# A change to a kernel

A Trainium2 kernel in raw Bass. Each change is traced through the code before it is run; then its result is given, and at the end why.

## The inputs

From the reference program:

~~~python
kernel_name = 'mk_xattn_ffn_d2_seqx_r8_8733a9'
~~~

The reference program's inputs, by name, type and shape:

~~~text
x: float32 [8, 128, 128]
ctx_1024: float32 [8, 128, 128]
L0_xattn_wqg: float32 [128]
L0_xattn_bqg: float32 [128]
L0_xattn_wkg: float32 [128]
L0_xattn_bkg: float32 [128]
L0_xattn_wvg: float32 [128]
L0_xattn_bvg: float32 [128]
L0_xattn_wql: float32 [128]
L0_xattn_bql: float32 [128]
L0_xattn_wkl: float32 [128]
L0_xattn_bkl: float32 [128]
L0_xattn_wvl: float32 [128]
L0_xattn_bvl: float32 [128]
L0_xattn_wp: float32 [128]
L0_xattn_bp: float32 [128]
L0_ffn_sim_matrix: float32 [128, 16]
L0_ffn_gates: float32 [16]
L0_ffn_q_proj: float32 [16, 128, 64]
L0_ffn_k_proj: float32 [16, 128, 64]
L0_ffn_v_proj: float32 [16, 128, 64]
L0_ffn_o_proj: float32 [16, 64, 128]
L1_xattn_Wk: float32 [128, 128]
L1_xattn_bk: float32 [128]
L1_xattn_Wq: float32 [128, 128]
L1_xattn_bq: float32 [128]
L1_xattn_Wc: float32 [128, 128]
L1_xattn_bc: float32 [128]
L1_ffn_Wg: float32 [128, 8]
L1_ffn_W1: float32 [8, 128, 176]
L1_ffn_W2: float32 [8, 128, 176]
L1_ffn_W3: float32 [8, 176, 128]
L1_ffn_Ws1: float32 [128, 352]
L1_ffn_Ws2: float32 [128, 352]
L1_ffn_Ws3: float32 [352, 128]
~~~

## The kernel

This version passes the check below. Parts that the changes do not touch are left out, as marked.

~~~python
import math
from contextlib import ExitStack
import concourse.bass as bass
from concourse import mybir
F32 = mybir.dt.float32
F32R = mybir.dt.float32r
BF16 = mybir.dt.bfloat16
I32 = mybir.dt.int32
U32 = mybir.dt.uint32
ALU = mybir.AluOpType
ACT = mybir.ActivationFunctionType
AX = mybir.AxisListType
NB = 8
T = 128
C = 128
H0, D0 = 4, 32
E0, HD = 16, 64
H1, D1 = 16, 8
E1, HID = 8, 176
HS = 2 * HID
HALF = NB // 2
EPS = 1e-5
NEG = -1e30
RUP = HS + E1 * HID
NSHARED = HS // 128
NROUTED = E1 * HID // 128
NCH = NSHARED + NROUTED + 1
S0_SCALE = C ** -0.5
A_SCALE = HD ** -0.5
S1_SCALE = D1 ** -0.5
Q3 = 4 * NB + 3
NU = 2 * NB
F4 = Q3 + 20
W4 = 14
LAST = F4 + 2 * NCH + 4
ON_POOL = 2 * NCH - 2
WQG, BQG, WQL, BQL, WVG, BVG, WVL, BVL, WP = range(9)
R_BP, R_BC, R_BK, R_BQ = range(4)
def bc(ap, axis, n):
    a = ap.unsqueeze(axis)
    shape = list(a.shape)
    shape[axis] = n
    return a.to_broadcast(shape)
def build(nc, x_d, ctx_d, ctxT_d, cols_d, rows_d, kv_d, wattn_d, wqkv_d, wo_d, wa_d, wb_d, wdn_d, wg_d, out_d):
    starts, ends = {}, {}
    with ExitStack() as ctx:
        def sb(name, shape, dt=F32):
            t = ctx.enter_context(nc.sbuf_tensor(name, shape, dt))
            ends[name] = nc.sbuf_base
            starts[name] = nc.sbuf_base - math.prod(shape[1:]) * mybir.dt.size(dt)
            return t
        def over(name, shape, dt, under, skip=0):
            at = starts[under] + skip
            assert at + math.prod(shape[1:]) * mybir.dt.size(dt) <= ends[under]
            return nc.alloc_sbuf_tensor_at(name, shape, dt, offset=at)
        def sem(name):
            return ctx.enter_context(nc.semaphore(name))
# ... lines 58 to 73 left out
        ident = sb("ident", [128, 128])
# ... lines 75 to 108 left out
        best = sb("best", [T, HALF, 8])
        where = sb("where", [T, HALF, 8], U32)
        wheref = sb("wheref", [T, HALF, 2])
        gin = sb("gin", [T, NB, E0])
        gex = sb("gex", [T, NB, E0])
        rw = sb("rw", [T, NB, E0])
        parts = sb("parts", [T, 2, 128], BF16)
        partsT = sb("partsT", [128, 2, T], BF16)
        rwT = sb("rwT", [HALF * E0, 2, T])
        wparts = sb("wparts", [T, NB, 128], BF16)
        wT = sb("wT", [128, NB * T], BF16)
        hm = sb("hm", [C, 2, E0, T])
        qk = sb("qk", [T, 2, 2 * HD])
        v2 = sb("v2", [T, 2, 2, HD])
        qkT = sb("qkT", [HD, 2, 2, T])
        s2 = sb("s2", [T, 2, T])
        mx2 = sb("mx2", [T, NB])
        nmx2 = sb("nmx2", [T, NB])
        den2 = sb("den2", [T, NB])
        rden2 = sb("rden2", [T, NB])
# ... lines 129 to 146 left out
        yq = sb("yq", [T, H1, D1])
        yT = sb("yT", [C, 2, T])
        vT = exT[:, 0, :, :].rearrange("p a n -> p (a n)").rearrange("p (v n) -> p v n", v=2)
        bd = exT[:, 1, :, :].rearrange("p a n -> p (a n)").rearrange("p (f v i n) -> p f v i n", f=2, v=2, i=HALF)
        early = mixT[:, :, :].rearrange("p r t -> p (r t)")
        sc = early[:, 0:512].rearrange("p (f v i e) -> p f v i e", f=2, v=2, i=HALF)
        sc2 = early[:, 512:1024].rearrange("p (f v i e) -> p f v i e", f=2, v=2, i=HALF)
        ff = hm[:, :, :, :].rearrange("p a e t -> p (a e t)").rearrange("p (k n) -> p k n", n=4 * T)
        gated, hid = ff[:, 0:2, :], ff[:, 2:4, :]
        outT = xna[:, :, :].rearrange("p b c -> p (b c)").rearrange("p (h n) -> p h n", h=2)
        x4hi = over("x4hi", [C, NB * T], F32R, "wqkv")
        x4lo = over("x4lo", [C, NB * T], F32R, "wqkv", 4 * NB * T)
        walo = over("walo", [C, RUP], F32R, "wa")
        wblo = over("wblo", [C, RUP], F32R, "wb")
        wdlo = over("wdlo", [128, NCH, C], F32R, "wdn")
        wahi = over("wahi", [C, RUP], F32R, "ksp")
        wbhi = over("wbhi", [C, RUP], F32R, "ksp", 4 * RUP)
        wdhi = sb("wdhi", [128, NCH, C], F32R)
        hparts = qs[:, :, :, :].rearrange("p b g t -> p (b g t)").rearrange("p (k n) -> p k n", n=4 * T)
# ... lines 166 to 168 left out
        rw_d = nc.dram_tensor("rw_rows", (NB * E0, T), F32, kind="Internal").ap()
        psum = ctx.enter_context(nc.psum_tensor("psum", [128, 8, 512], F32))
        PB = [psum[:, i, :] for i in (0, 4, 1, 5, 2, 6, 7, 3)]
# ... lines 172 to 212 left out
        yT_ready = sem("yT_ready"); c_ready = sem("c_ready"); x3_stats = sem("x3_stats")
        xn4_ready = sem("xn4_ready"); xn4T_ps = sem("xn4T_ps"); xn4T_ready = sem("xn4T_ready")
        rt_ps = sem("rt_ps"); rt_used = sem("rt_used"); rin_ready = sem("rin_ready"); rex_ready = sem("rex_ready")
        wparts_ready = sem("wparts_ready"); wT_ps = sem("wT_ps"); wT_ready = sem("wT_ready")
        up_ready = sem("up_ready"); gated_ready = sem("gated_ready"); prod_ready = sem("prod_ready")
        hid_ready = sem("hid_ready"); hhi_ready = sem("hhi_ready"); hlo_ready = sem("hlo_ready")
        x4hi_ready = sem("x4hi_ready"); x4lo_ready = sem("x4lo_ready")
        whi_ready = sem("whi_ready"); wlo_ready = sem("wlo_ready"); down_done = sem("down_done")
        out_ready = sem("out_ready"); stored = sem("stored")
        def bs(hf):
            return slice(HALF * hf, HALF * hf + HALF)
        def head_rows(h):
            return slice(D0 * h, D0 * h + D0)
        def chunk_rows(ch):
            return min(128, RUP - 128 * ch)
        def is_routed(k):
            return NSHARED <= k % NCH < NSHARED + NROUTED
        def n_routed(k):
            return NROUTED * (k // NCH) + min(max(k % NCH + 1 - NSHARED, 0), NROUTED)
        def routed_chunk(r):
            return (r - 1) // NROUTED * NCH + NSHARED + (r - 1) % NROUTED
        def rwm_of(b):
            return 0 if b in (1, 3, 5) else 1
        def rwm_turn(b):
            return (1, 1, 2, 2, 3, 3, 4, 5)[b]
        def tail(hf):
            return Q3 + 2 * (HALF * hf + HALF - 1) + 10
        def quarter(j):
            return slice(32 * j, 32 * j + 32)
        def score_bank(j):
            return 2 * (j % 2)
        def turned_score_bank(j):
            return 4 + 3 * (j % 2)
        def key_bank(hf):
            return 0 if hf else 5
        def turned_key_bank(b):
            return (6, 7, 7, 3, 7, 3, 7, 3)[b]
        def keys_of(hf):
            return slice(HALF * H1 * hf, HALF * H1 * hf + HALF * H1)
        def query_bank(b):
            return 7 if b < HALF else 6
        def router_bank(hf):
            return 5 if hf else 6
        def weights_in(hf):
            return tail(hf) + 6 + 3 * hf
        def b_read(eng, k):
            if is_routed(k):
                eng.wait_ge(prod_ready, n_routed(k))
            else:
                eng.wait_ge(hid_ready, k + 1)
        block = ctx.enter_context(nc.Block())
        @block.sync
        def _(sp):
            sp.dma_start(xr[:, bs(0), :], x_d[:, bs(0), :]).then_inc(ld_x[0], 16)
            sp.dma_start(cx[:, bs(0), :], ctx_d[:, bs(0), :]).then_inc(ld_ctx[0], 16)
            sp.dma_start(xr[:, bs(1), :], x_d[:, bs(1), :]).then_inc(ld_x[1], 16)
            sp.dma_start(cx[:, bs(1), :], ctx_d[:, bs(1), :]).then_inc(ld_ctx[1], 16)
            sp.dma_start(rowv[:, :], rows_d.partition_broadcast(128)).then_inc(ld_vec, 16)
            sp.dma_start(cxT[:, :], ctxT_d).then_inc(ld_ctxT, 16)
            sp.dma_start(wattn[:, :, :], wattn_d).then_inc(ld_attn, 16)
            sp.dma_start(wqkv[:, :, :], wqkv_d).then_inc(ld_qkv, 16)
            sp.dma_start(wo[:, :, :], wo_d).then_inc(ld_o, 16)
            sp.dma_start(wa[:, :], wa_d).then_inc(ld_up, 16)
            sp.dma_start(wb[:, :], wb_d).then_inc(ld_up, 16)
            sp.dma_start(wg[:, :], wg_d).then_inc(ld_up, 16)
            full = RUP // 128
            sp.dma_start(wdn[:, 0:full, :], wdn_d[0:full * 128, :].rearrange("(k p) c -> p k c", p=128)).then_inc(ld_dn, 16)
            sp.dma_start(wdn[0:RUP - full * 128, full, :], wdn_d[full * 128:RUP, :]).then_inc(ld_dn, 16)
            def store_rw(hf):
                rows_of = slice(HALF * E0 * hf, HALF * E0 * hf + HALF * E0)
                sp.wait_ge(rwT_ready, hf + 1)
                sp.dma_start(rw_d[rows_of, :], rwT[:, hf, :]).then_inc(rw_stored, 16)
                sp.wait_ge(rw_stored, 16 * (hf + 1))
            def load_rwb(b):
                if b < HALF:
                    sp.wait_ge(att_ready, 2)
                else:
                    sp.wait_ge(hm_ready, 4 * (b - 1))
                sp.dma_start(rwb[b % 2].rearrange("p e t -> p (e t)"),
                             rw_d[E0 * b:E0 * b + E0, :].rearrange("e t -> (e t)").partition_broadcast(128)).then_inc(ld_rwb[b % 2], 16)
            def load_rwm(b):
                if b >= 2:
                    sp.wait_ge(mix_ready, b if b == NB - 1 else b - 1)
                for j in range(2):
                    sp.dma_start(rwm[rwm_of(b)][HD * j:HD * j + HD, :, :],
                                 rw_d[E0 * b:E0 * b + E0, :].rearrange("(r j) t -> j r t", j=2)[j, :, :].partition_broadcast(HD)).then_inc(ld_rwm[rwm_of(b)], 16)
            store_rw(0)
            load_rwb(2)
            load_rwb(3)
            load_rwm(0)
            load_rwm(1)
            store_rw(1)
            for b in range(HALF, NB):
                load_rwb(b)
                load_rwm(b - 2)
            load_rwm(NB - 2)
            load_rwm(NB - 1)
            for hf in range(2):
                sp.wait_ge(out_ready, hf + 1)
                sp.dma_start(out_d[:, 512 * hf:512 * hf + 512], outT[:, hf, :]).then_inc(stored, 16)
            sp.wait_ge(stored, 32)
        @block.gpsimd
        def _(pool):
            steps = [0]
            def link(ins):
                steps[0] += 1
                ins.then_inc(pool_step, 1)
                pool.wait_ge(pool_step, steps[0])
            link(nc.gpsimd.memset(ident[:, :], 0.0))
            nc.gpsimd.affine_select(out=ident[:, :], in_=ident[:, :], compare_op=ALU.not_equal, fill=1.0, base=0,
# ... lines 323 to 325 left out
            def power(dst, src, signal):
                nc.gpsimd.tensor_tensor(dst, src, m16[:, 0:src.shape[1]], ALU.pow).then_inc(signal, 1)
            def rstd_of(n, k, b0, b1):
                pool.wait_ge(ve_ready, n)
                power(rstd[:, k, b0:b1], ve[:, k, b0:b1], rstd_ready)
# ... lines 331 to 340 left out
            for hf in range(2):
                rstd_of(3 + hf, 1, HALF * hf, HALF * hf + HALF)
                pool.wait_ge(hn_ready, hf + 1)
                power(rhn[:, bs(hf)], hn[:, bs(hf)], rhn_ready)
            nc.gpsimd.memset(wparts[:, :, :], 0.0).then_inc(zeroed, 1)
            nc.gpsimd.memset(msp[:, :, :], 0.0).then_inc(zeroed, 1)
            link(nc.gpsimd.memset(vm[:, :, :, :], 0.0))
            link(nc.gpsimd.memset(vm[:, :, :, D1:D1 + 1], 1.0))
            def fill_vm(b):
                if b >= 2:
                    pool.wait_ge(pv_done, b - 1)
                nc.gpsimd.tensor_copy(vm[:, b % 2, :, 0:D1], cx[:, b, :].rearrange("p (h i) -> p h i", i=D1)).then_inc(vm_ready, 1)
            def add_bc(b):
                pool.wait_ge(xn3_ready, b + 1)
                nc.gpsimd.tensor_tensor(xr[:, b, :], xr[:, b, :], rows[:, R_BC, :], ALU.add).then_inc(xbc_ready, 1)
            pool.wait_ge(ld_ctx[0], 16)
            pool.wait_ge(ld_ctx[1], 16)
            def low_part(dst, src, hi):
                return nc.gpsimd.tensor_tensor(dst, src, hi.bitcast(F32), ALU.subtract)
            def split_weights(ch):
                n = chunk_rows(ch)
                c = slice(128 * ch, 128 * ch + n)
                pool.wait_ge(whi_ready, ch + 1)
                low_part(walo[:, c], wa[:, c], wahi[:, c])
                low_part(wblo[:, c], wb[:, c], wbhi[:, c])
                low_part(wdlo[0:n, ch, :], wdn[0:n, ch, :], wdhi[0:n, ch, :]).then_inc(wlo_ready, 1)
            for b in range(NB):
                rstd_of(5 + b, 2, b, b + 1)
# ... lines 369 to 374 left out
            def split_x4(hf):
                cols4 = slice(512 * hf, 512 * hf + 512)
                pool.wait_ge(x4hi_ready, hf + 1)
                low_part(x4lo[:, cols4], xn4T[:, cols4], x4hi[:, cols4]).then_inc(x4lo_ready, 1)
            def split_hidden(k):
                n = chunk_rows(k % NCH)
                pool.wait_ge(hhi_ready, k + 1)
                if k >= 3:
                    pool.wait_ge(down_done, k - 2)
                low_part(hlo[0:n, k % 3, :], hid[0:n, k % 2, :], hhi[0:n, k % 3, :]).then_inc(hlo_ready, 1)
            for s in range(Q3, LAST):
                for b in range(NB):
# ... lines 387 to 396 left out
        def _(act):
            act.dma_start(colsim[:, :], cols_d).then_inc(ld_vec, 16)
            for h in range(H0):
                act.dma_start(kv[head_rows(h), :, :].rearrange("p v e -> p (v e)"), kv_d[h, :].partition_broadcast(D0)).then_inc(ld_vec, 16)
            act.wait_ge(ld_vec, 16 * 6)
            nc.scalar.activation(sgate[:, :], gates[:, :], ACT.Exp, scale=-1.0).then_inc(egate_ready, 1)
            def scaled_values(v, w, b):
                act.wait_ge(ld_ctxT, 16)
                nc.scalar.activation(vT[:, v, :], cxT[:, :], ACT.Identity, bias=cols[:, b:b + 1],
                                     scale=cols[:, w:w + 1]).then_inc(vT_ready, 1)
            def exp_channels(hf):
                act.wait_ge(sc_ready, hf + 1)
                nc.scalar.activation(sc2[:, hf, :, :, :], sc[:, hf, :, :, :], ACT.Exp, scale=S0_SCALE).then_inc(sce_ready, 1)
            def take_xn2T(hf):
                act.wait_ge(xn2T_ps, hf + 1)
                nc.scalar.activation(xn2T[:, bs(hf), :].rearrange("p b t -> p (b t)"), PB[6 + hf][:, :], ACT.Copy).then_inc(xn2T_ready, 1)
            def gate_exp(hf):
                act.wait_ge(gin_ready, hf + 1)
                nc.scalar.activation(gex[:, 0:HALF, :], gin[:, 0:HALF, :], ACT.Exp).then_inc(gex_ready, 1)
            def take_rwT(hf):
                act.wait_ge(rwT_ps, hf + 1)
                nc.scalar.activation(rwT[:, hf, :], PB[7 if hf else 2][0:HALF * E0, 0:T], ACT.Copy).then_inc(rwT_ready, 1)
            def high_keys(hf):
                act.wait_ge(kp_ready, hf + 1)
                nc.scalar.activation(ksp[:, keys_of(hf), 0:4:2, :].bitcast(F32R), bc(PB[key_bank(hf)][:, :].rearrange("p (h d) -> p h d", d=D1), 2, 2),
                                     ACT.Copy).then_inc(khi_ready, 1)
            def repeat_low_keys(hf):
                act.wait_ge(klo_ready, hf + 1)
                nc.scalar.activation(ksp[:, keys_of(hf), 3, :], ksp[:, keys_of(hf), 1, :], ACT.Copy).then_inc(ksp_ready, 1)
            def take_ks(b):
                act.wait_ge(ksT_ps, b + 1)
                nc.scalar.activation(ks[:, b, :, :].rearrange("p g t -> p (g t)"), PB[turned_key_bank(b)][:, :], ACT.Copy).then_inc(ks_ready, 1)
# ... lines 429 to 446 left out
            act.wait_ge(partsT_ps, 1)
            nc.scalar.activation(partsT[:, :, :].rearrange("p b t -> p (b t)"), PB[1][:, 0:T].bitcast(BF16), ACT.Copy).then_inc(partsT_ready, 1)
            def wide_marks():
                nc.scalar.activation(selw[:, :, :], bc(part8[:, :], 2, HID), ACT.Copy).then_inc(c_sel, 1)
                nc.scalar.activation(sel4[:, :, :], bc(part4[:, :], 2, 128), ACT.Copy).then_inc(c_sel, 1)
            def take_qkv(b):
                act.wait_ge(qkv_done, 4 * b + 4)
                if b >= 2:
                    act.wait_ge(aT_ps, b - 1)
                bank = PB[0 if b % 2 == 0 else 2]
                nc.scalar.activation(qk[:, b % 2, :], bank[:, 0:2 * HD], ACT.Copy)
                nc.scalar.activation(v2[:, b % 2, :, :], bc(bank[:, 2 * HD:3 * HD], 1, 2), ACT.Copy).then_inc(qk_ready, 1)
            def take_qkT(b):
                act.wait_ge(qkT_ps, b + 1)
                if b >= 2:
                    act.wait_ge(s2_ps, b - 1)
                nc.scalar.activation(qkT[:, b % 2, :, :].rearrange("p a t -> p (a t)"), PB[1][0:HD, 0:2 * T], ACT.Copy).then_inc(qkT_ready, 1)
            def exp2(b):
                act.wait_ge(s2_ready, b + 1)
                act.wait_ge(nmx_ready, b + 1)
                if b >= 2:
                    act.wait_ge(pT2_ps, b - 1)
                nc.scalar.activation(pn[:, b % 2, :], s2[:, b % 2, :], ACT.Exp, bias=nmx2[:, b:b + 1], scale=A_SCALE,
                                     accum_out=den2[:, b:b + 1]).then_inc(p2_ready, 1)
            def take_pT(b):
                act.wait_ge(pT2_ps, b + 1)
                if b >= 2:
                    act.wait_ge(aT_ps, b - 1)
                nc.scalar.activation(pT2[:, b % 2, :], PB[3][:, 0:T], ACT.Copy).then_inc(pT2_ready, 1)
            def take_aT(b):
                act.wait_ge(aT_ps, b + 1)
                if b >= 2:
                    act.wait_ge(mix_ready, b - 1)
                nc.scalar.activation(aT[:, b % 2, :], PB[3][:, 0:T], ACT.Copy).then_inc(aT_ready, 1)
            def take_xn3T(b):
                act.wait_ge(xn3T_ps, b + 1)
                if b >= 1:
                    act.wait_ge(qp_ready, b)
                nc.scalar.activation(xn3T[:, :], PB[query_bank(b)][:, 0:T], ACT.Copy).then_inc(xn3T_ready, 1)
            def take_qs(b):
                act.wait_ge(qsT_ps, b + 1)
                if b >= HALF:
                    act.wait_ge(mix_ready, NB - 2 if b < 6 else NB)
                nc.scalar.activation(qs[:, b, :, :].rearrange("p g t -> p (g t)"), PB[query_bank(b)][:, :], ACT.Copy).then_inc(qs_ready, 1)
            def exp3(h):
                b, p = h // 2, h % 2
                act.wait_ge(sT_ready, h + 1)
                if h == 0:
                    act.wait_ge(hm_ready, 4 * NB)
                if b >= 2:
                    act.wait_ge(pv_done, b - 1)
                nc.scalar.activation(exT[:, b % 2, 2 * p:2 * p + 2, :], turned_pair, ACT.Exp).then_inc(ex_ready, 1)
            def take_mT(b):
                act.wait_ge(mT_ps, b + 1)
                if b >= 2:
                    act.wait_ge(sT_ready, 2 * (b - 1))
                nc.scalar.activation(mT[:, b % 2, :], PB[1][:, 0:T], ACT.Copy).then_inc(mT_ready, 1)
            def take_y(b):
                act.wait_ge(pv_done, b + 1)
                if b >= 1:
                    act.wait_ge(z_ps, b)
                nc.scalar.activation(ysb[:, :, :].rearrange("p g t -> p (g t)"), PB[3][:, :], ACT.Copy).then_inc(y_ready, 1)
            def take_yT(b):
                act.wait_ge(yT_ps, b + 1)
                if b >= 2:
                    act.wait_ge(c_ready, b - 1)
                nc.scalar.activation(yT[:, b % 2, :], PB[1][:, T:2 * T], ACT.Copy).then_inc(yT_ready, 1)
            def take_x3(b):
                act.wait_ge(x3_stats, b + 1)
                nc.scalar.activation(xr[:, b, :], PB[5][:, 0:C], ACT.Copy).then_inc(x3_ready, 1)
            def take_xn4T(hf):
                act.wait_ge(xn4T_ps, hf + 1)
                nc.scalar.activation(xn4T[:, 512 * hf:512 * hf + 512], PB[router_bank(hf)][:, :], ACT.Copy).then_inc(xn4T_ready, 1)
                act.wait_ge(xn4T_ready, hf + 1)
                nc.scalar.activation(x4hi[:, 512 * hf:512 * hf + 512], xn4T[:, 512 * hf:512 * hf + 512], ACT.Copy).then_inc(x4hi_ready, 1)
            def high_weights(ch):
                n = chunk_rows(ch)
                c = slice(128 * ch, 128 * ch + n)
# ... lines 525 to 529 left out
                nc.scalar.activation(wbhi[:, c], wb[:, c], ACT.Copy)
                nc.scalar.activation(wdhi[0:n, ch, :], wdn[0:n, ch, :], ACT.Copy).then_inc(whi_ready, 1)
            def high_hidden(k):
                n = chunk_rows(k % NCH)
                act.wait_ge(hid_ready, k + 1)
                if k >= 3:
                    act.wait_ge(down_done, k - 2)
                nc.scalar.activation(hhi[0:n, k % 3, :], hid[0:n, k % 2, :], ACT.Copy).then_inc(hhi_ready, 1)
            def router_exp(hf):
                act.wait_ge(rin_ready, hf + 1)
                nc.scalar.activation(gex[:, 0:HALF, 0:E1], gin[:, 0:HALF, 0:E1], ACT.Exp).then_inc(rex_ready, 1)
            def take_wT(hf):
                act.wait_ge(wT_ps, hf + 1)
                nc.scalar.activation(wT[:, 512 * hf:512 * hf + 512], PB[router_bank(hf)][:, 0:256].bitcast(BF16), ACT.Copy).then_inc(wT_ready, 1)
            def silu(k):
                act.wait_ge(up_ready, k + 1)
                if k >= 2:
                    b_read(act, k - 2)
                n = chunk_rows(k % NCH)
                nc.scalar.activation(gated[0:n, k % 2, :], PB[0 if k % 2 == 0 else 2][0:n, :], ACT.Silu).then_inc(gated_ready, 1)
            def result(hf):
                act.wait_ge(down_done, NCH * (hf + 1))
                nc.scalar.activation(outT[:, hf, :], PB[5 if hf else 6][:, :], ACT.Copy).then_inc(out_ready, 1)
            for s in range(LAST):
                if s - F4 in (NCH + 3, 2 * NCH + 3):
# ... lines 555 to 605 left out
        def _(dve):
            steps = [0]
            def link(ins):
                steps[0] += 1
                ins.then_inc(dve_step, 1)
                dve.wait_ge(dve_step, steps[0])
            V = nc.vector
            def stats(k, b0, b1):
                for b in range(b0, b1):
                    ins = V.bn_stats(st[:, k, b, :], xr[:, b, :])
                link(ins)
                spread_of(k, b0, b1)
            def spread_of(k, b0, b1):
                for b in range(b0, b1):
                    ins = V.bn_aggr(mv[:, k, b, :], st[:, k, b, :])
                link(ins)
                V.tensor_scalar(ve[:, k, b0:b1], mv[:, k, b0:b1, 1], EPS, None, ALU.add).then_inc(ve_ready, 1)
            def normalise(dst, k, b0, b1, n, signal):
                dve.wait_ge(rstd_ready, n)
                for b in range(b0, b1):
                    ins = V.tensor_scalar(dst[:, b, :], xr[:, b, :], mv[:, k, b, 0:1], rstd[:, k, b:b + 1],
                                          ALU.subtract, ALU.mult)
                ins.then_inc(signal, 1)
            def eight_best(e):
                for i in range(HALF):
                    ins = V.max(best[:, i, :], lg[:, i, 0:e])
                link(ins)
            def places(e):
                for i in range(HALF):
                    ins = V.max_index(where[:, i, :], best[:, i, :], lg[:, i, 0:e])
                link(ins)
                link(V.tensor_copy(wheref[:, :, :], where[:, :, 0:2]))
            def two_best(e):
                a, b = f1[:, 0:HALF, 0:e], f2[:, 0:HALF, 0:e]
                V.tensor_tensor(a, bc(wheref[:, :, 0], 2, e), bc(order[:, 0:e], 1, HALF), ALU.is_equal)
                link(V.tensor_tensor(b, bc(wheref[:, :, 1], 2, e), bc(order[:, 0:e], 1, HALF), ALU.is_equal))
                link(V.tensor_tensor(a, a, b, ALU.add))
            def weigh(e, n, mask, p):
                link(V.tensor_tensor(p, gex[:, 0:n, 0:e], mask, ALU.mult))
                link(V.tensor_reduce(gv[:, 4, 0:n], p, AX.X, ALU.add))
                link(V.reciprocal(gv[:, 5, 0:n], gv[:, 4, 0:n]))
                return V.tensor_tensor(p, p, bc(gv[:, 5, 0:n], 2, e), ALU.mult)
            def three_parts(p, into, signal):
                n, e = p.shape[1], p.shape[2]
                left = ga[:, 0:n, 0:e]
                link(V.tensor_copy(into[0], p))
                link(V.tensor_tensor(left, p, into[0], ALU.subtract))
                link(V.tensor_copy(into[1], left))
                link(V.tensor_tensor(left, left, into[1], ALU.subtract))
                V.tensor_copy(into[2], left).then_inc(signal, 1)
            def prepare():
                dve.wait_ge(ld_vec, 16 * 6)
                dve.wait_ge(c_ones, 1)
                V.tensor_scalar(wp2[:, :], cols[:, WP:WP + 1], 2.0, None, ALU.mult)
                V.tensor_scalar(rows[:, R_BQ, :], rows[:, R_BQ, :], S1_SCALE, None, ALU.mult)
                V.tensor_scalar(kb[:, 0, :], kv[:, 1, :], float(T), None, ALU.mult)
                V.tensor_scalar(kb[:, 1, :], kv[:, 3, :], float(T), None, ALU.mult)
                V.tensor_tensor(sim2[:, :], sim, sim, ALU.mult).then_inc(sim2_ready, 1)
            def marks():
                dve.wait_ge(c_id, 1)
                V.tensor_reduce(part16[:, :], ident[:, 0:3 * E0].rearrange("p (m e) -> p e m", m=3), AX.X, ALU.add)
                V.tensor_reduce(part8[:, :], ident[:, 0:3 * E1].rearrange("p (m e) -> p e m", m=3), AX.X, ALU.add)
                V.tensor_reduce(part4[:, :], ident[:, :].rearrange("p (j a g) -> p g j a", j=4, a=8)[:, :, :, 0:2], AX.XY, ALU.add).then_inc(c_part, 1)
            def sim_norm():
                dve.wait_ge(simsum_ready, 1)
                V.tensor_scalar(sim2[:, :], PB[7][:, 0:E0], 1e-24, None, ALU.max).then_inc(ssq_ready, 1)
            def gate_levels():
                dve.wait_ge(egate_ready, 1)
                link(V.tensor_scalar(sgate[:, :], sgate[:, :], 1.0, None, ALU.add))
                V.reciprocal(sgate[:, :], sgate[:, :])
# ... lines 676 to 709 left out
            def low_keys(hf):
                dve.wait_ge(khi_ready, hf + 1)
                V.tensor_tensor(ksp[:, keys_of(hf), 1, :], PB[key_bank(hf)][:, :].rearrange("p (h d) -> p h d", d=D1),
                                ksp[:, keys_of(hf), 0, :], ALU.subtract).then_inc(klo_ready, 1)
            def channel_softmax(hf):
                w = sc[:, hf, :, :, :].rearrange("p v i e -> p (v i) e")
                e = sc2[:, hf, :, :, :].rearrange("p v i e -> p (v i) e")
                dve.wait_ge(zeroed, 1)
                dve.wait_ge(sce_ready, hf + 1)
                link(V.tensor_reduce(cs[:, hf, :], e, AX.X, ALU.add))
                link(V.reciprocal(cs[:, hf, :], cs[:, hf, :]))
                link(V.scalar_tensor_tensor(out=w, in0=e, scalar=wp2[:, 0:1], in1=bc(cs[:, hf, :], 2, D0), op0=ALU.mult, op1=ALU.mult))
            def turn_heads(hf):
                w = sc[:, hf, :, :, :].rearrange("p v i e -> p (v i) e")
                for h in range(H0):
                    r = head_rows(h)
                    ins = V.transpose(bd[r, hf, :, :, r].rearrange("p v i e -> p (v i) e"), w[r, :, :])
                ins.then_inc(bd_ready, 1)
            def after_channels(hf):
                dve.wait_ge(att_ready, hf + 1)
                x = xr[:, bs(hf), :].rearrange("p b c -> p (b c)")
                V.tensor_tensor(x, x, PB[4 + hf][:, :], ALU.add).then_inc(x1_ready, 1)
                dve.wait_ge(x1_ready, hf + 1)
                stats(1, HALF * hf, HALF * hf + HALF)
            def norms(hf):
                n = hn[:, bs(hf)]
                link(V.tensor_tensor(n, rstd[:, 1, bs(hf)], rstd[:, 1, bs(hf)], ALU.mult))
                link(V.scalar_tensor_tensor(out=n, in0=n, scalar=float(C), in1=mv[:, 1, bs(hf), 1], op0=ALU.mult, op1=ALU.mult))
                V.tensor_scalar(n, n, 1e-24, None, ALU.max).then_inc(hn_ready, 1)
# ... lines 739 to 789 left out
            dve.wait_ge(simr_ready, 1)
            V.tensor_tensor(simn[:, :], sim, sim2[:, :], ALU.mult).then_inc(simn_ready, 1)
            channel_scores(1, 2)
            gate_levels()
# ... lines 794 to 796 left out
            def scale_hidden(i):
                b, q = i // 4, i % 4
                if i >= 8:
                    dve.wait_ge(qkv_done, i - 7)
                if b < 2:
                    dve.wait_ge(rb_ready, i + 1)
                    weights = PB[4 if i % 2 == 0 else 6][:, :].rearrange("p (e t) -> p e t", e=4)
                else:
                    dve.wait_ge(ld_rwb[b % 2], 16 * (b // 2))
                    weights = rwb[b % 2][:, 4 * q:4 * q + 4, :]
                V.tensor_tensor(hm[:, b % 2, 4 * q:4 * q + 4, :], bc(xn2T[:, b, :], 1, 4), weights, ALU.mult).then_inc(hm_ready, 1)
            def split(src, dst, hi, lo):
                s4 = bc(src[:, :].rearrange("p (h d) -> p h d", d=D1), 2, 2)
                link(V.tensor_copy(dst[:, :, hi, :].bitcast(F32R), s4))
                return V.tensor_tensor(dst[:, :, lo, :], s4, dst[:, :, hi, :], ALU.subtract)
            def split_q(b):
                dve.wait_ge(qp_ready, b + 1)
                if b >= 1:
                    dve.wait_ge(qsT_ps, b)
                link(V.scalar_tensor_tensor(out=qf[:, :], in0=PB[query_bank(b)][:, 0:C], scalar=S1_SCALE, in1=rows[:, R_BQ, :],
                                            op0=ALU.mult, op1=ALU.add))
                split(qf, qsp, slice(0, 2), slice(2, 4)).then_inc(qsp_ready, 1)
            def softmax2_max(b):
                dve.wait_ge(s2_ps, b + 1)
                V.tensor_tensor_reduce(s2[:, b % 2, :], PB[1][:, 0:T], causal[:, :], 1.0, NEG, ALU.add, ALU.max,
                                       mx2[:, b:b + 1]).then_inc(s2_ready, 1)
                dve.wait_ge(s2_ready, b + 1)
                V.tensor_scalar(nmx2[:, b:b + 1], mx2[:, b:b + 1], -A_SCALE, None, ALU.mult).then_inc(nmx_ready, 1)
            def softmax2_norm(b):
                dve.wait_ge(p2_ready, b + 1)
                link(V.reciprocal(rden2[:, b:b + 1], den2[:, b:b + 1]))
                V.tensor_scalar(pn[:, b % 2, :], pn[:, b % 2, :], rden2[:, b:b + 1], None, ALU.mult).then_inc(pn_ready, 1)
            def mix(b):
                dve.wait_ge(ld_rwm[rwm_of(b)], 32 * rwm_turn(b))
                dve.wait_ge(aT_ready, b + 1)
                if b >= 1:
                    dve.wait_ge(o_ready, b)
                V.tensor_tensor(mixT[:, :, :], bc(aT[:, b % 2, :], 1, E0 // 2), rwm[rwm_of(b)][:, :, :], ALU.mult).then_inc(mix_ready, 1)
            def after_mixture(b):
                dve.wait_ge(o_ready, b + 1)
                V.tensor_tensor(xr[:, b, :], xr[:, b, :], PB[5][:, 0:C], ALU.add).then_inc(x2_ready, 1)
                dve.wait_ge(x2_ready, b + 1)
                stats(2, b, b + 1)
            def softmax3(h):
                b, p = h // 2, h % 2
                dve.wait_ge(s3_ready, h + 1)
                if b >= 2:
                    dve.wait_ge(msp_ready, b - 1)
                V.tensor_reduce(negm[:, b % 2, 2 * p:2 * p + 2, :], score_pair.rearrange("p j (g k) -> p j g k", g=4),
                                AX.X, ALU.max, negate=True).then_inc(mx3_ready, 1)
            def split_m(b):
                if b == 0:
                    dve.wait_ge(zeroed, 4)
                else:
                    dve.wait_ge(mT_ps, b)
                dve.wait_ge(mx3_ready, 2 * b + 2)
                link(V.tensor_copy(msp[:, :, 0:4].bitcast(F32R), negm[:, b % 2, :, :]))
                V.tensor_tensor(msp[:, :, 4:8], negm[:, b % 2, :, :], msp[:, :, 0:4], ALU.subtract).then_inc(msp_ready, 1)
            def divide(b):
                dve.wait_ge(z_ps, b + 1)
                bank = PB[3][:, :].rearrange("p (h c) -> p h c", c=32)
                link(V.reciprocal(ry[:, :], bank[:, :, D1]))
                if b >= 1:
                    dve.wait_ge(yT_ps, b)
                V.tensor_tensor(yq[:, :, :], bank[:, :, 0:D1], bc(ry[:, :], 2, D1), ALU.mult).then_inc(z_used, 1)
            def after_attention(b):
                dve.wait_ge(c_ready, b + 1)
                V.bn_stats(st[:, 3, b, :], PB[5][:, 0:C]).then_inc(x3_stats, 1)
                dve.wait_ge(x3_stats, b + 1)
                spread_of(3, b, b + 1)
            def route(hf, step):
                if step == 0:
                    dve.wait_ge(rt_ps, hf + 1)
                    V.tensor_copy(lg[:, 0:HALF, 0:E1], PB[router_bank(hf)][:, 0:HALF * E1].rearrange("p (b e) -> p b e", e=E1)).then_inc(rt_used, 1)
                    dve.wait_ge(rt_used, hf + 1)
                    eight_best(E1)
                    V.tensor_tensor(gin[:, 0:HALF, 0:E1], lg[:, 0:HALF, 0:E1], bc(best[:, :, 0], 2, E1), ALU.subtract).then_inc(rin_ready, 1)
                if step == 1:
                    places(E1)
                if step == 2:
                    two_best(E1)
            def route_weights(hf, step):
                if step == 0:
                    dve.wait_ge(rex_ready, hf + 1)
                    link(weigh(E1, HALF, f1[:, 0:HALF, 0:E1], rw[:, 0:HALF, 0:E1]))
                if step == 1:
                    dve.wait_ge(zeroed, 3)
                    three_parts(rw[:, 0:HALF, 0:E1], [wparts[:, bs(hf), E1 * j:E1 * j + E1] for j in range(3)], wparts_ready)
            def hidden(k):
                ch = k % NCH
                n = chunk_rows(ch)
                bank = PB[7 if k % 2 == 0 else 1][0:n, :]
                dve.wait_ge(gated_ready, k + 1)
                if k >= 2:
                    dve.wait_ge(hlo_ready, k - 1)
                if not is_routed(k):
                    V.tensor_tensor(hid[0:n, k % 2, :], gated[0:n, k % 2, :], bank, ALU.mult).then_inc(hid_ready, 1)
                    return
                V.tensor_tensor(hid[:, k % 2, :], gated[:, k % 2, :], bank, ALU.mult).then_inc(prod_ready, 1)
                dve.wait_ge(prod_ready, n_routed(k))
                V.tensor_tensor(hid[:, k % 2, :], hid[:, k % 2, :], PB[3 if n_routed(k) % 2 == 1 else 4][:, :], ALU.mult).then_inc(hid_ready, 1)
            def low_hidden(k):
                n = chunk_rows(k % NCH)
                dve.wait_ge(hhi_ready, k + 1)
                dve.wait_ge(down_done, k - 2)
                dve.wait_ge(hlo_ready, k)
                V.tensor_tensor(hlo[0:n, k % 3, :], hid[0:n, k % 2, :], hhi[0:n, k % 3, :].bitcast(F32), ALU.subtract).then_inc(hlo_ready, 1)
            scale_hidden(0)
            scale_hidden(1)
            dve.wait_ge(c_pool, 3)
# ... lines 907 to 954 left out
        def _(pe):
# ... lines 956 to 958 left out
            def sum_keys(hf):
                pe.wait_ge(ld_ctx[hf], 16)
                for i in range(HALF):
                    b = HALF * hf + i
                    for h in range(H0):
                        r = head_rows(h)
                        last = mm(PB[1 + 2 * hf][r, D0 * i:D0 * i + D0], ones[:, 0:D0], cx[:, b, r], start=True, stop=True)
                last.then_inc(k1_ready, 1)
            def sum_queries(hf):
                pe.wait_ge(xn1_ready, hf + 1)
                for i in range(HALF):
                    b = HALF * hf + i
                    for h in range(H0):
                        r = head_rows(h)
                        mm(PB[2 * hf][r, D0 * i:D0 * i + D0], xna[:, b, r], cx[:, b, r], start=True, stop=True)
                        last = mm(PB[2 * hf][r, HALF * D0 + i:HALF * D0 + i + 1], xna[:, b, r], ones[:, 0:1], start=True, stop=True)
                last.then_inc(s_ready, 1)
            def add_rows(bank, r):
                pe.wait_ge(ld_vec, 16 * 6)
                pe.wait_ge(c_id, 1)
                mm(bank[:, :], ident[:, :], bc(rows[:, r, :], 1, HALF), start=True, stop=False)
# ... lines 980 to 1003 left out
            def attend_channels(hf):
                pe.wait_ge(bd_ready, hf + 1)
                for i in range(HALF):
                    b = HALF * hf + i
                    for v in range(2):
                        last = mm(PB[4 + hf][:, C * i:C * i + C], vT[:, v, T * b:T * b + T], bd[:, hf, v, i, :],
                                  start=False, stop=(v == 1 and i == HALF - 1))
                last.then_inc(att_ready, 1)
            def turn_x2(hf):
                pe.wait_ge(ks_ready, 7 if hf else 1)
                pe.wait_ge(xn2_ready, hf + 1)
                for i in range(HALF):
                    last = tr(PB[6 + hf][:, T * i:T * i + T], xnb[:, HALF * hf + i, :], ident[:, :])
                last.then_inc(xn2T_ps, 1)
# ... lines 1018 to 1026 left out
            def turn_rw(hf):
                if hf:
                    pe.wait_ge(xn2T_ready, 2)
                else:
                    pe.wait_ge(s_used, 2)
                pe.wait_ge(rw_ready, hf + 1)
                tr(PB[7 if hf else 2][0:HALF * E0, 0:T], rw[:, bs(hf), :].rearrange("p b e -> p (b e)"), ident[:, :]).then_inc(rwT_ps, 1)
# ... lines 1034 to 1085 left out
            def turn_qk(b):
                if b >= 1:
                    pe.wait_ge(s2_ready, b)
                else:
                    pe.wait_ge(partsT_ready, 1)
                pe.wait_ge(qk_ready, b + 1)
                tr(PB[1][0:HD, 0:T], qk[:, b % 2, 0:HD], ident[:, :])
                tr(PB[1][0:HD, T:2 * T], qk[:, b % 2, HD:2 * HD], ident[:, :]).then_inc(qkT_ps, 1)
            def scores2(b):
                pe.wait_ge(qkT_ready, b + 1)
                mm(PB[1][:, 0:T], qkT[:, b % 2, 0, :], qkT[:, b % 2, 1, :], start=True, stop=True).then_inc(s2_ps, 1)
            def turn_p(b):
                if b >= 1:
                    pe.wait_ge(aT_ready, b)
                else:
                    pe.wait_ge(ks_ready, NB)
                pe.wait_ge(pn_ready, b + 1)
                tr(PB[3][:, 0:T], pn[:, b % 2, :], ident[:, :]).then_inc(pT2_ps, 1)
            def attend2(b):
                pe.wait_ge(pT2_ready, b + 1)
                mm(PB[3][:, 0:T], v2[:, b % 2, :, :].rearrange("p j d -> p (j d)"), pT2[:, b % 2, :], start=True, stop=True).then_inc(aT_ps, 1)
# ... lines 1107 to 1116 left out
            def turn_x3(b):
                if b == 0:
                    pe.wait_ge(rwT_ready, 2)
                elif b == HALF:
                    pe.wait_ge(hm_ready, 4 * NB)
                else:
                    pe.wait_ge(qs_ready, b)
                pe.wait_ge(xn3_ready, b + 1)
                tr(PB[query_bank(b)][:, 0:T], xna[:, b, :], ident[:, :]).then_inc(xn3T_ps, 1)
            def project_q(b):
                pe.wait_ge(xn3T_ready, b + 1)
                mm(PB[query_bank(b)][:, 0:C], xn3T[:, :], wattn[:, 1, :], start=True, stop=True).then_inc(qp_ready, 1)
            def turn_q(b):
                pe.wait_ge(qsp_ready, b + 1)
                for g in range(4):
                    last = tr(PB[query_bank(b)][:, T * g:T * g + T], qsp[:, 4 * g:4 * g + 4, :, :].rearrange("p j a d -> p (j a d)"), ident[:, :])
                last.then_inc(qsT_ps, 1)
# ... lines 1134 to 1145 left out
            def turn_m(b):
                if b == 0:
                    pe.wait_ge(s2_ready, NB)
                else:
                    pe.wait_ge(mT_ready, b)
                pe.wait_ge(msp_ready, b + 1)
                tr(PB[1][:, 0:T], msp[:, :, :].rearrange("p j c -> p (j c)"), ident[:, :]).then_inc(mT_ps, 1)
            def turned_scores(h):
                b, p = h // 2, h % 2
# ... lines 1155 to 1179 left out
            def turn_y(b):
                pe.wait_ge(y_ready, b + 1)
                for g in range(4):
                    last = tr(PB[3][:, T * g:T * g + T], ysb[:, g, :], ident[:, :])
                last.then_inc(z_ps, 1)
            def turn_divided(b):
                if b >= 1:
                    pe.wait_ge(yT_ready, b)
                pe.wait_ge(z_used, b + 1)
                tr(PB[1][:, T:2 * T], yq[:, :, :].rearrange("p h d -> p (h d)"), ident[:, :]).then_inc(yT_ps, 1)
            def bring_x(b):
                if b == 0:
                    pe.wait_ge(x2_ready, NB)
                else:
                    pe.wait_ge(x3_ready, b)
                pe.wait_ge(xbc_ready, b + 1)
                mm(PB[5][:, 0:C], ident[:, :], xr[:, b, :], start=True, stop=False)
            def project_c(b):
                pe.wait_ge(yT_ready, b + 1)
                mm(PB[5][:, 0:C], yT[:, b % 2, :], wattn[:, 2, :], start=False, stop=True).then_inc(c_ready, 1)
# ... lines 1200 to 1208 left out
            def router(hf):
                pe.wait_ge(xn4T_ready, hf + 1)
                if hf == 0:
                    pe.wait_ge(ld_up, 48)
                for i in range(HALF):
                    b = HALF * hf + i
                    last = mm(PB[router_bank(hf)][:, E1 * i:E1 * i + E1], xn4T[:, T * b:T * b + T], wg[:, :], start=True, stop=True)
                last.then_inc(rt_ps, 1)
            def turn_w(hf):
                pe.wait_ge(rt_used, hf + 1)
                pe.wait_ge(wparts_ready, hf + 1)
                for i in range(HALF):
                    last = tr(PB[router_bank(hf)][:, 0:256].bitcast(BF16)[:, T * i:T * i + T], wparts[:, HALF * hf + i, :], identb[:, :])
                last.then_inc(wT_ps, 1)
            def up(k):
                hf, ch = k // NCH, k % NCH
                n = chunk_rows(ch)
                c0 = 128 * ch
                cols4 = slice(512 * hf, 512 * hf + 512)
                def three(bank, hi, lo):
                    for j, (w, x) in enumerate(((hi, x4hi), (hi, x4lo), (lo, x4hi))):
                        last = mm(bank[0:n, :], w[:, c0:c0 + n], x[:, cols4], start=(j == 0), stop=(j == 2))
                    return last
# ... lines 1232 to 1236 left out
                        pe.wait_ge(yT_ready, NB)
                else:
                    pe.wait_ge(gated_ready, k - 1)
                    b_read(pe, k - 2)
                pe.wait_ge(x4lo_ready, hf + 1)
                if hf == 0:
                    pe.wait_ge(wlo_ready, ch + 1)
                three(PB[0 if k % 2 == 0 else 2], wahi, walo)
                last = three(PB[7 if k % 2 == 0 else 1], wbhi, wblo)
                if is_routed(k):
                    r = n_routed(k)
                    if r == 1:
                        pe.wait_ge(z_used, NB)
                    if r >= 3:
                        pe.wait_ge(hid_ready, routed_chunk(r - 2) + 1)
                    pe.wait_ge(wT_ready, hf + 1)
                    last = mm(PB[3 if r % 2 == 1 else 4][:, :], selw[:, :, :].rearrange("p e j -> p (e j)")[:, c0 - 128 * NSHARED:c0 - 128 * NSHARED + 128],
                              wT[:, 512 * hf:512 * hf + 512], start=True, stop=True)
                last.then_inc(up_ready, 1)
            def down(k):
                hf, ch = k // NCH, k % NCH
                n = chunk_rows(ch)
                bank = PB[5 if hf else 6]
                pe.wait_ge(hhi_ready, k + 1)
                if ch == 0:
                    pe.wait_ge(wT_ready, hf + 1)
                for j, (w, h) in enumerate(((wdhi, hhi), (wdlo, hhi), (wdhi, hlo))):
                    if j == 2:
                        pe.wait_ge(hlo_ready, k + 1)
                    last = mm(bank[:, :], w[0:n, ch, :], h[0:n, k % 3, :], start=(ch == 0 and j == 0), stop=(ch == NCH - 1 and j == 2))
                last.then_inc(down_done, 1)
                if ch == 0:
                    pe.wait_ge(x3_ready, HALF * (hf + 1))
                    for i in range(HALF):
                        mm(bank[:, T * i:T * i + T], xr[:, HALF * hf + i, :], ident[:, :], start=False, stop=False)
# ... lines 1272 to 1332 left out
def kernel(**inputs):
# ... lines 1334 to 1358 left out
    for name, v in laid.items():
        v = np.ascontiguousarray(v)
        arrays[f"{name}_dram"] = v
        args.append(nc.dram_tensor(f"{name}_dram", v.shape, mybir.dt.from_np(v.dtype), kind="ExternalInput").ap())
    out = nc.dram_tensor("out_dram", (C, NB * T), F32, kind="ExternalOutput").ap()
# ... lines 1364 to 1367 left out
~~~

## The check

Each version is built for the chip and then run in the instruction-level simulator with its race detector on. The run must end, and the outputs must be finite and agree with the reference within bounds. A version can fail by a data race, a semaphore race, a deadlock, NaN or inf, wrong values, a read of memory that it has not written, or a refusal by the build. The simulator fills memory that was never written with NaN and refuses most reads of bytes that still belong to an earlier tile.

## Change 1, to the kernel above

~~~diff
--- before.py
+++ after.py
@@ -34,6 +34,7 @@
 W4 = 14
 LAST = F4 + 2 * NCH + 4
 ON_POOL = 2 * NCH - 2
+BY_PE = 3
 WQG, BQG, WQL, BQL, WVG, BVG, WVL, BVL, WP = range(9)
 R_BP, R_BC, R_BK, R_BQ = range(4)
 def bc(ap, axis, n):
@@ -115,8 +116,8 @@
         parts = sb("parts", [T, 2, 128], BF16)
         partsT = sb("partsT", [128, 2, T], BF16)
         rwT = sb("rwT", [HALF * E0, 2, T])
-        wparts = sb("wparts", [T, NB, 128], BF16)
-        wT = sb("wT", [128, NB * T], BF16)
+        wparts = sb("wparts", [T, HALF, 128], BF16)
+        wT = sb("wT", [128, HALF * T], BF16)
         hm = sb("hm", [C, 2, E0, T])
         qk = sb("qk", [T, 2, 2 * HD])
         v2 = sb("v2", [T, 2, 2, HD])
@@ -153,6 +154,10 @@
         sc2 = early[:, 512:1024].rearrange("p (f v i e) -> p f v i e", f=2, v=2, i=HALF)
         ff = hm[:, :, :, :].rearrange("p a e t -> p (a e t)").rearrange("p (k n) -> p k n", n=4 * T)
         gated, hid = ff[:, 0:2, :], ff[:, 2:4, :]
+        ww = ff[:, 4:8, :]
+        ww_d = nc.dram_tensor("ww_rows", (2 * E1, HALF * T), F32, kind="Internal").ap()
+        wwT = sb("wwT", [E1 * HALF, 2, T])
+        rww = sb("rww", [T, E1, HALF])
         outT = xna[:, :, :].rearrange("p b c -> p (b c)").rearrange("p (h n) -> p h n", h=2)
         x4hi = over("x4hi", [C, NB * T], F32R, "wqkv")
         x4lo = over("x4lo", [C, NB * T], F32R, "wqkv", 4 * NB * T)
@@ -219,6 +224,8 @@
         x4hi_ready = sem("x4hi_ready"); x4lo_ready = sem("x4lo_ready")
         whi_ready = sem("whi_ready"); wlo_ready = sem("wlo_ready"); down_done = sem("down_done")
         out_ready = sem("out_ready"); stored = sem("stored")
+        ww_ready = sem("ww_ready"); wwT_ps = sem("wwT_ps"); wwT_ready = sem("wwT_ready"); ww_stored = sem("ww_stored")
+        ld_ww = [sem(f"ld_ww{i}") for i in range(4)]
         def bs(hf):
             return slice(HALF * hf, HALF * hf + HALF)
         def head_rows(h):
@@ -229,6 +236,14 @@
             return NSHARED <= k % NCH < NSHARED + NROUTED
         def n_routed(k):
             return NROUTED * (k // NCH) + min(max(k % NCH + 1 - NSHARED, 0), NROUTED)
+        def experts_of(r):
+            u = 128 * ((r - 1) % NROUTED)
+            while u < 128 * ((r - 1) % NROUTED) + 128:
+                n = min(HID - u % HID, 128 - u % 128)
+                yield u // HID, u % 128, n
+                u += n
+        def ww_loaded(r):
+            return 16 * sum(len(list(experts_of(i))) for i in range(BY_PE + 1, r + 1) if i % 4 == r % 4)
         def routed_chunk(r):
             return (r - 1) // NROUTED * NCH + NSHARED + (r - 1) % NROUTED
         def rwm_of(b):
@@ -254,7 +269,7 @@
         def router_bank(hf):
             return 5 if hf else 6
         def weights_in(hf):
-            return tail(hf) + 6 + 3 * hf
+            return tail(hf) + 6
         def b_read(eng, k):
             if is_routed(k):
                 eng.wait_ge(prod_ready, n_routed(k))
@@ -307,9 +322,30 @@
                 load_rwm(b - 2)
             load_rwm(NB - 2)
             load_rwm(NB - 1)
-            for hf in range(2):
+            def store_ww(hf):
+                sp.wait_ge(wwT_ready, hf + 1)
+                sp.dma_start(ww_d[E1 * hf:E1 * hf + E1, :].rearrange("e (b t) -> (e b) t", t=T), wwT[:, hf, :]).then_inc(ww_stored, 16)
+                sp.wait_ge(ww_stored, 16 * (hf + 1))
+            def load_ww(r):
+                if r > BY_PE + 4:
+                    sp.wait_ge(hid_ready, routed_chunk(r - 4) + 1)
+                else:
+                    sp.wait_ge(qkv_done, 4 * NB)
+                for e, p, n in experts_of(r):
+                    sp.dma_start(ww[p:p + n, r % 4, :], ww_d[E1 * ((r - 1) // NROUTED) + e, :].partition_broadcast(n)).then_inc(ld_ww[r % 4], 16)
+            def store_out(hf):
                 sp.wait_ge(out_ready, hf + 1)
                 sp.dma_start(out_d[:, 512 * hf:512 * hf + 512], outT[:, hf, :]).then_inc(stored, 16)
+            store_ww(0)
+            for r in range(BY_PE + 1, NROUTED + 1):
+                load_ww(r)
+            store_ww(1)
+            for r in range(NROUTED + 1, NROUTED + 5):
+                load_ww(r)
+            store_out(0)
+            for r in range(NROUTED + 5, 2 * NROUTED + 1):
+                load_ww(r)
+            store_out(1)
             sp.wait_ge(stored, 32)
         @block.gpsimd
         def _(pool):
@@ -539,8 +575,11 @@
                 act.wait_ge(rin_ready, hf + 1)
                 nc.scalar.activation(gex[:, 0:HALF, 0:E1], gin[:, 0:HALF, 0:E1], ACT.Exp).then_inc(rex_ready, 1)
             def take_wT(hf):
-                act.wait_ge(wT_ps, hf + 1)
-                nc.scalar.activation(wT[:, 512 * hf:512 * hf + 512], PB[router_bank(hf)][:, 0:256].bitcast(BF16), ACT.Copy).then_inc(wT_ready, 1)
+                act.wait_ge(wwT_ps, hf + 1)
+                nc.scalar.activation(wwT[:, hf, :], PB[router_bank(hf)][0:E1 * HALF, 256:256 + T], ACT.Copy).then_inc(wwT_ready, 1)
+                if hf == 0:
+                    act.wait_ge(wT_ps, 1)
+                    nc.scalar.activation(wT[:, :], PB[router_bank(hf)][:, 0:256].bitcast(BF16), ACT.Copy).then_inc(wT_ready, 1)
             def silu(k):
                 act.wait_ge(up_ready, k + 1)
                 if k >= 2:
@@ -879,9 +918,13 @@
                 if step == 0:
                     dve.wait_ge(rex_ready, hf + 1)
                     link(weigh(E1, HALF, f1[:, 0:HALF, 0:E1], rw[:, 0:HALF, 0:E1]))
-                if step == 1:
+                    if hf:
+                        dve.wait_ge(wwT_ps, 1)
+                    V.tensor_copy(rww[:, :, :].rearrange("p e b -> p b e"), rw[:, 0:HALF, 0:E1]).then_inc(ww_ready, 1)
+                if step == 1 and hf == 0:
+                    dve.wait_ge(ww_ready, 1)
                     dve.wait_ge(zeroed, 3)
-                    three_parts(rw[:, 0:HALF, 0:E1], [wparts[:, bs(hf), E1 * j:E1 * j + E1] for j in range(3)], wparts_ready)
+                    three_parts(rw[:, 0:HALF, 0:E1], [wparts[:, :, E1 * j:E1 * j + E1] for j in range(3)], wparts_ready)
             def hidden(k):
                 ch = k % NCH
                 n = chunk_rows(ch)
@@ -894,7 +937,12 @@
                     return
                 V.tensor_tensor(hid[:, k % 2, :], gated[:, k % 2, :], bank, ALU.mult).then_inc(prod_ready, 1)
                 dve.wait_ge(prod_ready, n_routed(k))
-                V.tensor_tensor(hid[:, k % 2, :], hid[:, k % 2, :], PB[3 if n_routed(k) % 2 == 1 else 4][:, :], ALU.mult).then_inc(hid_ready, 1)
+                if n_routed(k) <= BY_PE:
+                    weights = PB[3 if n_routed(k) % 2 == 1 else 4][:, :]
+                else:
+                    dve.wait_ge(ld_ww[n_routed(k) % 4], ww_loaded(n_routed(k)))
+                    weights = ww[:, n_routed(k) % 4, :]
+                V.tensor_tensor(hid[:, k % 2, :], hid[:, k % 2, :], weights, ALU.mult).then_inc(hid_ready, 1)
             def low_hidden(k):
                 n = chunk_rows(k % NCH)
                 dve.wait_ge(hhi_ready, k + 1)
@@ -1216,6 +1264,10 @@
                 last.then_inc(rt_ps, 1)
             def turn_w(hf):
                 pe.wait_ge(rt_used, hf + 1)
+                pe.wait_ge(ww_ready, hf + 1)
+                tr(PB[router_bank(hf)][0:E1 * HALF, 256:256 + T], rww[:, :, :].rearrange("p e b -> p (e b)"), ident[:, :]).then_inc(wwT_ps, 1)
+                if hf:
+                    return
                 pe.wait_ge(wparts_ready, hf + 1)
                 for i in range(HALF):
                     last = tr(PB[router_bank(hf)][:, 0:256].bitcast(BF16)[:, T * i:T * i + T], wparts[:, HALF * hf + i, :], identb[:, :])
@@ -1243,13 +1295,13 @@
                     pe.wait_ge(wlo_ready, ch + 1)
                 three(PB[0 if k % 2 == 0 else 2], wahi, walo)
                 last = three(PB[7 if k % 2 == 0 else 1], wbhi, wblo)
-                if is_routed(k):
+                if is_routed(k) and n_routed(k) <= BY_PE:
                     r = n_routed(k)
                     if r == 1:
                         pe.wait_ge(z_used, NB)
                     if r >= 3:
                         pe.wait_ge(hid_ready, routed_chunk(r - 2) + 1)
-                    pe.wait_ge(wT_ready, hf + 1)
+                    pe.wait_ge(wT_ready, 1)
                     last = mm(PB[3 if r % 2 == 1 else 4][:, :], selw[:, :, :].rearrange("p e j -> p (e j)")[:, c0 - 128 * NSHARED:c0 - 128 * NSHARED + 128],
                               wT[:, 512 * hf:512 * hf + 512], start=True, stop=True)
                 last.then_inc(up_ready, 1)
@@ -1258,8 +1310,10 @@
                 n = chunk_rows(ch)
                 bank = PB[5 if hf else 6]
                 pe.wait_ge(hhi_ready, k + 1)
-                if ch == 0:
-                    pe.wait_ge(wT_ready, hf + 1)
+                if k == 0:
+                    pe.wait_ge(wT_ready, 1)
+                if k == NCH:
+                    pe.wait_ge(wwT_ready, 2)
                 for j, (w, h) in enumerate(((wdhi, hhi), (wdlo, hhi), (wdhi, hlo))):
                     if j == 2:
                         pe.wait_ge(hlo_ready, k + 1)
~~~

### Trace

1. Hunks in order.
   - Constant `BY_PE = 3`.
   - `wparts` and `wT` are halved.
   - New: `ww` (a view of `ff[:, 4:8, :]`), DRAM `ww_d`, SBUF `wwT` and `rww`, semaphores `ww_ready`, `wwT_ps`, `wwT_ready`, `ww_stored`, `ld_ww[0..3]`.
   - Helpers `experts_of` and `ww_loaded`.
   - `weights_in(1)` moves from tail+9 to tail+6.
   - Sync gains `store_ww`, `load_ww` and `store_out`.
   - Scalar `take_wT` reads two regions of the router bank.
   - Vector writes `rww`, and splits parts only for half 0. `hidden` reads `ww` for r > 3.
   - Tensor `turn_w` adds an fp32 transpose to columns 256:384. `up` builds weights only for r <= 3. `down` gets changed waits.

2. Space and shapes. `wparts` and `wT` each drop from 2048 to 1024 bytes. `wwT` adds 1024 and `rww` adds 128, so the net is 896 bytes less. HS = 352 and RUP = 1760, so NSHARED = 2, NROUTED = 11, NCH = 14. `wT` is read only for r <= 3, where hf = 0 and columns 0:512 exist. `wparts[:, HALF * hf + i, :]` runs only at hf = 0, index 0..3, inside the new shape.

3. Is the layout right? `rww` is filled as (p, e, b) and its transpose has row 4e+b. `store_ww` writes 32 rows of 128 to `ww_d[E1*hf:E1*hf+E1]` as `(e b) t`, so `ww_d[8hf+e, 128b+t]` is the weight. `hid` columns are 128b+t as well. For r = 4, u = 384: expert 2, p = 0, n = 128 (min(176-32, 128)). For r = 5, u = 512: expert 2, n = 16, then expert 3 at p = 16, n = 112. For r = 11, u = 1280: expert 7, n = 128. For r = 12 the row base is 8. Every slot gets all 128 partitions, so the values match.

4. Does `ww` overlay live data? `hm` holds 8 pieces of 512 and pieces 4..7 are `hm[:, 1]`, used by odd b. Loads 4..7 wait `qkv_done >= 32`, the last reader count, and each of those matmuls followed its `hm_ready`. `gated` and `hid` are pieces 0..3. Load 8 goes to slot 0 and waits `hid_ready >= routed_chunk(4) + 1` = 6, after the read by r = 4. Load 16 waits routed_chunk(12)+1 = 17. Slot reuse is covered by those waits.

5. Can a `ld_ww` wait pass early? `ww_loaded(8)` sums all pieces of r = 4 and r = 8. The r = 8 pieces start only after hidden for r = 4 consumed its full count, and the wait asks for every increment issued so far. The total cannot be reached with a piece missing.

6. Is DRAM ordered? `store_ww` waits `wwT_ready`, then `ww_stored` for the full 16*(hf+1), before any load is issued. The Trainium skill's page on DMA says only that full count shows the data has landed. The halves use different rows, so a late load of half 0 cannot meet the store of half 1.

7. Can the sync queue deadlock? Loads 8..11 need at most `hid_ready` 9. `store_ww(1)` needs the second transpose. Loads 12..15 need 10..13. `store_out(0)` needs `down_done` 14, which needs hidden 0..13, whose loads (up to r = 11) are earlier in the queue. Load 16 serves k = 20, after that output. No cycle appears in the printed lines. The scheduling loops using `weights_in` are left out, so the exact positions of the moved half-1 work are not guessed.

8. Removed waits on Tensor. For r >= 4 the `hid_ready` and `wT_ready` waits go, together with the writes to PB[3]/PB[4] that they protected. The up banks 0, 2, 7 and 1 still use `gated_ready` and `b_read`. `down(14)` overwrites bank 5 and now waits `wwT_ready >= 2`, the Scalar copy out of that bank. `down(0)` waits `wT_ready` 1, issued after both Scalar reads of bank 6. Both accumulation groups start behind the evacuation.

9. `rww` and `rw`. The Vector copy follows `link(weigh(...))`. At half 1 it waits `wwT_ps >= 1`, so the first transpose has read `rww`. Half 0 step 1 waits `ww_ready`, so `rw` is read out before the next `weigh`. Both are ordered.

10. The router bank inside `turn_w(0)`. Tensor runs
   `tr(PB[router_bank(hf)][0:E1 * HALF, 256:256 + T], ...).then_inc(wwT_ps, 1)`,
   then `pe.wait_ge(wparts_ready, hf + 1)`, then four transposes into columns 0:256 of the same bank, PB[6], on all 128 partitions. Scalar runs `act.wait_ge(wwT_ps, hf + 1)` and reads PB[6][0:32, 256:384]. Does anything hold the four transposes until that read ends? `wparts_ready` comes from Vector's `three_parts`, which waits only `ww_ready` and `zeroed`. Neither depends on Scalar's copy. Tensor does not wait `wwT_ready` until `down(14)`. Conversely, Scalar's first read does not wait `wT_ps`; that wait comes after it. So a Scalar read and Tensor writes in the same bank and the same quadrant 0 have no order between them.

11. Do the disjoint columns excuse it? The bytes do not overlap, so this is no byte race. The Trainium skill's page on PSUM says collisions go by bank and quadrant, also at disjoint columns, and that semaphores must guard by bank. The old `take_wT` waited `wT_ps` for all four transposes before its read; the new early read loses that. Could timing always separate them? Vector needs five small dependent operations before `wparts_ready`, and Scalar's copy is short, but Scalar may arrive late behind other queued work. No semaphore excludes the overlap.

12. Is bank sharing visibly tolerated elsewhere? PB[5] in the x3 stage is guarded across engines: `take_x3` waits `x3_stats`, the end of Vector's read, rather than `c_ready`. PB[1] holds mT in 0:T and yT in T:2T, but Tensor consumes yT in `project_c` behind `yT_ready`. `turned_scores` is partly left out, and the loop order is not printed, so that pair neither proves nor refutes tolerance. In the new code Tensor never consumes `wwT`, so no such consumer wait exists.

13. At half 1 `turn_w` returns after the one transpose, and the next bank-5 writer is `down(14)` behind `wwT_ready`. The conflict is confined to half 0.

14. Weighing. Data layout, slots, DRAM and space all close. The one open place is bank 6 in half 0: Scalar's read of `wwT` columns against Tensor's four bf16 transposes. If the detector judges PSUM by bank and ordering, it is expected to report this. If it looks only at bytes or at actual overlap, the version would pass, since the values are right. The forecast is a PSUM bank conflict, with real uncertainty about the detector's granularity.

Verdict before the run: it fails with a data race (chance of passing: 46 in 100).

### Result

The version failed with a data race.

~~~text
PsumBankConflict: PSUM bank conflict (core 0): Activation READ(psum) and the earlier PE WRITE(psum) both use PSUM bank 7, partitions 0-31, and nothing orders them: the earlier instruction is PE instruction #1090 and engine Activation is only synchronized with PE instructions through #1086.
Prior Instruction I-3476 :  PE Matmult out=[dt.bfloat16@psum_set+7552:[[8192, 128], [1, 128]]] in=[dt.bfloat16@identb_set:[[128, 128], [1, 128]], dt.bfloat16@wparts_set+384:[[512, 128], [1, 128]]] start_tensor_calc=True stop_tensor_calc=True is_transpose=True tile_size=(128, 128) tile_position=(0, 0)  update:S[wT_ps]++1
Current Instruction I-827 : ACT Activation wait:S[wwT_ps]>=1 out=[dt.float32@wwT_set:[[256, 32], [1, 128]]] in=[dt.float32@psum_set+3840:[[4096, 32], [1, 128]], 0, 1, 0] func=ActivationFunctionType.Copy  update:S[wwT_ready]++1
~~~

## Trying a fix

Step 10 found this. Activation I-827 reads PSUM bank 7, which is PB[6], from offset 3840. PE I-3476 is the fourth wparts transpose: PE #1090, four past the synchronized #1086. Waiting wT_ps in take_wT before that read closes it and gives Tensor no new wait.

~~~diff
--- before.py
+++ after.py
@@ -577,7 +577,8 @@
             def take_wT(hf):
                 act.wait_ge(wwT_ps, hf + 1)
+                if hf == 0:
+                    act.wait_ge(wT_ps, 1)
                 nc.scalar.activation(wwT[:, hf, :], PB[router_bank(hf)][0:E1 * HALF, 256:256 + T], ACT.Copy).then_inc(wwT_ready, 1)
                 if hf == 0:
-                    act.wait_ge(wT_ps, 1)
                     nc.scalar.activation(wT[:, :], PB[router_bank(hf)][:, 0:256].bitcast(BF16), ACT.Copy).then_inc(wT_ready, 1)
             def silu(k):
~~~

Both Scalar reads of PB[6] now follow all five transposes, and down(0) still waits wT_ready for both. The same call already waited wT_ps, and wparts_ready needs nothing from wwT_ready, so no cycle is added. The bf16 transposes leave columns 256:384 intact. No count or space changes. The remaining risk is a second fault hidden by the first, likely around the moved half-1 work in left-out loops or the ww loads. A pass is likely. Chance of passing: 82 in 100.

The patched version passed the check.

The run confirms that waiting `wT_ps` before Scalar's first read ends the conflict, and that no second fault stood behind it in the simulator; the patched version was not run on a chip. It cures the fault. It gives up the overlap of Scalar's `wwT` copy, and so of the start of `store_ww(0)`, with `three_parts` and the four transposes. A Tensor wait for `wwT_ready` before those transposes would also order the pair, but was not tried.

## Why change 1 failed

The rule that decides: two engines' accesses to one PSUM bank and the same 32 partitions need an order between them, even at disjoint columns. It comes from the message, and the Trainium skill's page on PSUM agrees. Before the change, the one read in `take_wT` stood behind `wT_ps`, which the last transpose signals. On a chip, by that page, accesses that overlap raise `PSUM_COLLISION` and can return wrong data.

The trace in hindsight. The verdict before the run was right, at a chance of passing of 46 in 100. Steps 10 and 11 decided it and hold. The result settles the doubt of step 14: the detector goes by bank, partitions and ordering, so disjoint columns excuse nothing. Step 7 could not see the scheduling loops for the moved half-1 work; the patched version ran to its end, so no deadlock arose there in the simulator. Steps 3 to 6, on layout, overlay, semaphore counts and DRAM order, agree with that passing run.

To carry over. When a change adds a second result to a PSUM bank with its own semaphore, check that each access the change adds or moves there is ordered, before or after, against every access that another engine makes to that bank and quadrant, even at disjoint columns.
